# A change to a kernel

A Trainium2 kernel in raw Bass for eight cores. Each change is traced through the code before it is run; then its result is given, and at the end why.

## The inputs

From the reference program:

~~~python
kernel_name = 'mk_hybrid_d1_jaxref_r4_1393a5'
~~~

The reference program's inputs, by name, type and shape, before any split over the cores:

~~~text
L0_attn_a_hidden_states: float32 [16, 1024, 256]
L0_attn_a_Wq: float32 [256, 256]
L0_attn_a_bq: float32 [256]
L0_attn_a_Wk: float32 [256, 256]
L0_attn_a_bk: float32 [256]
L0_attn_a_Wv: float32 [256, 256]
L0_attn_a_bv: float32 [256]
L0_attn_a_Wo: float32 [256, 256]
L0_attn_a_bo: float32 [256]
L0_attn_a_gru_const: float32 [1, 16, 1, 1]
L0_attn_a_gru_W: float32 [8, 16]
L0_attn_a_gru_b: float32 [8]
L0_attn_a_rel_embed: float32 [80, 16]
L0_attn_b_Wqa: float32 [256, 64]
L0_attn_b_Wqb: float32 [64, 256]
L0_attn_b_Wkva: float32 [256, 32]
L0_attn_b_Wkvb: float32 [32, 128]
L0_attn_b_Wout: float32 [256, 256]
L0_attn_b_bout: float32 [256]
L0_ffn_rhs: float32 [256, 256]
~~~

## The kernel

This version passes the check below. Parts that the changes do not touch are left out, as marked.

~~~python
from contextlib import ExitStack
import numpy as np
import concourse.bass as bass
from concourse import mybir
ALU = mybir.AluOpType
ACT = mybir.ActivationFunctionType
F32 = mybir.dt.float32
BF16 = mybir.dt.bfloat16
AX_X = mybir.AxisListType.X
CORES = 8
P = 128
N = 1024
# ... lines 13 to 152 left out
def wait_past(eng, sem, value):
    if value > 0:
        eng.wait_ge(sem, value)
def front_a(nc, a, ident, identb, eps, qw, rs, tabs, tabsb, skew, far_rows, rs_row, gall, q1, k1, kd1, g1, gate1, vt, B, shared,
# ... lines 157 to 162 left out
    def wait_parts_stored(eng, b):
        for j in range(QK):
            eng.wait_ge(s_qk_out[j], 16 * (b + 1))
        for m in range(KE):
            eng.wait_ge(s_kd_out[m], 16 * (b + 1))
    def wait_gates_stored(eng, b):
        eng.wait_ge(s_g_out, G_OUTS * 16 * (b + 1))
    def wait_stored(eng, b):
        wait_parts_stored(eng, b)
        wait_gates_stored(eng, b)
# ... lines 173 to 184 left out
        def sem(name):
            return nc.alloc_semaphore("fa_" + name)
# ... lines 187 to 635 left out
                        for t in range(VG):
                            at = (half * VG + t) * P
                            for k in range(KE):
                                i = pe.matmul(vg[half][:, t, 0:E + 2 * H], hT[:, k, at:at + P], wvg[:, k, :],
                                              start=(k == 0), stop=(k == KE - 1))
                        i.then_inc(s_v, 1)
                def project_qk(b, j):
                    pe.wait_ge(s_vt, 2 * b + 1)
                    wait_past(pe, s_ev, QK * b + j - 1)
                    w, m = j // KE, j % KE
                    for c in range(2):
                        for k in range(KE):
                            i = pe.matmul(qp[:, j % 2, c * BANK:(c + 1) * BANK], wqk[:, w, k, m * P:(m + 1) * P],
                                          hT[:, k, c * BANK:(c + 1) * BANK], start=(k == 0), stop=(k == KE - 1))
                    i.then_inc(s_qk, 1)
                def turn_weights():
                    pe.wait_ge(s_w, W_QUANT)
                    pe.wait_ge(s_vt, 2)
                    for k in range(KE):
                        for t in range(KE):
                            i = pe.transpose(wt_ps[:, k, t * P:(t + 1) * P], wquant[:, t, k * P:(k + 1) * P], identb[:])
                    i.then_inc(s_wt, 1)
                def turn_gates(b):
                    pe.wait_ge(s_gp, GATE * (b + 1))
                    pe.wait_ge(s_vt, 2 * (b + 1))
                    for t in range(NT):
                        pe.transpose(gate_tp[:, t * P // BANK, t * P % BANK:t * P % BANK + P], z[:, 3, t, :], ident[:])
                        i = pe.transpose(gtp[0:3 * H, t * P:(t + 1) * P], gs[:, t].rearrange("p s h -> p (s h)"), identb[:])
                    i.then_inc(s_gt, 1)
                table_rows()
                pe.wait_ge(w_in, 16 * W_LOADS)
                for b in range(B):
                    turn_h(b)
                    project_v_gates(b)
                    project_qk(b, 0)
                    project_qk(b, 1)
                    if b == 0:
                        turn_weights()
                    project_qk(b, 2)
                    turn_gates(b)
                    project_qk(b, 3)
    return Front(load_tables, wait_parts_stored, wait_stored)
def attend(nc, tag, B, life, ident, identb, q, k, values, o, inverse, shared, early, pending, far=None, selectors=None):
    causal = far is None
    KG = 1 if causal else G
    K0 = SH_ROW + 3
    KT = K0 if causal else K_FAR
    with ExitStack() as ctx:
        def sb(name, shape, dt):
            return ctx.enter_context(nc.sbuf_tensor(tag + name, shape, dt))
        def sem(name):
            return ctx.enter_context(nc.semaphore(tag + name))
        prob = sb("prob", [P, 2, G, N], F32)
        QA = [early[0] if n == 0 else sb(f"QA{n}", [K0 if causal else K_ODD, G, N], BF16) for n in range(SETS)]
        KA = [early[1] if n == 0 else sb(f"KA{n}", [KT, KG, N], BF16) for n in range(SETS)]
        if not causal:
            DA = [early[3] if n == 0 else sb(f"DA{n}", [P, G, N // 2], BF16) for n in range(SETS)]
            above = sb("above", [P, 2, N // 2], F32)
        OS, rows01, maskb = shared.out, shared.rows01, shared.maskb
        mx = sb("mx", [P, 2, G, NT], F32)
        mrest = sb("mrest", [P, G * NT], F32)
        mparts = sb("mparts", [P, 3, G * NT], BF16)
        mT = sb("mT", [3 * G * NT, P], BF16)
        ROW = G * N // P
        den, iden, iparts = shared.den, shared.iden, shared.iparts
        if not causal:
            kd, g1, gate, far_rows, gall, tabs, tabsb, (bf16_tables_in, f32_tables_in) = far
            table_landed = 16 * P // STRIP
            gates = sb("gates", [P, G, N], F32)
            near = sb("near", [P, 2, NEAR], F32)
            DGB = shared.item[:].rearrange("p k n -> p (k n)").bitcast(BF16).rearrange("p (t g c) -> p t g c", t=NT, g=G)
        sc = ctx.enter_context(nc.psum_tensor(tag + "sc", [P, 2, N], F32))
        mp = ctx.enter_context(nc.psum_tensor(tag + "mp", [P, 2, BANK], F32))
        op = ctx.enter_context(nc.psum_tensor(tag + "op", [P, N], F32))
        mtp = mp[:, 1, :].bitcast(BF16)
        s_set = sem("prepared")
        s_ones = sem("ones")
        s_select_in = None if causal else sem("selectors_in")
        s_select = None if causal else sem("selectors_bf16")
        s_masked = sem("later_keys_cleared") if causal else None
# ... lines 716 to 721 stand in the diff
        s_exp = sem("exp_done")
        PV_0 = 2
        s_pv = sem("key_block_summed")
        s_max_mm = sem("max_scores_ready")
        MAX_0 = 2
        s_max = sem("max_done")
        s_m = sem("max_parts")
        M_STEPS = 5 if causal else 4
        s_mt = sem("max_transposed")
        s_mT = sem("max_copied")
        s_sh = [sem(f"shift_in{n}") for n in range(SETS)]
        OS_0 = 1
        s_os = life.enter_context(nc.semaphore(tag + "out_copied"))
        O_0 = G * 16
        s_o = life.enter_context(nc.semaphore(tag + "out_stored"))
        DEN_0 = 16
        s_den = life.enter_context(nc.semaphore(tag + "sums_in"))
        s_item = life.enter_context(nc.semaphore(tag + "first_item_in"))
        s_inv = life.enter_context(nc.semaphore(tag + "inverse_steps"))
        I_0 = 3 * 16
        s_i = life.enter_context(nc.semaphore(tag + "inverses_stored"))
        PROD_0 = 1
        s_prod = None if causal else sem("near_products")
        NEAR_0 = 2
        s_near = None if causal else sem("near_added")
        s_gates = [None if causal else sem(f"gates_in{n}") for n in range(2)]
        s_dgb = None if causal else sem("gate_diagonals_bf16")
        FIRST_BANKS = 8
        loads = 13 if causal else 18
        early_loads = loads + (1 if causal else 2)
        last = B * HG
        todo_s = score_units(causal)
        todo_m = max_units() if causal else [(i, (g,), 0, N) for i in range(NT) for g in range(G)]
        SU, MU = len(todo_s), len(todo_m)
        assert MU % 2 == 0 and SU % 2 == 0
        through = [sum(u[0] <= j for u in todo_s) for j in range(NT)]
        max_through = [sum(u[0] <= i for u in todo_m) for i in range(NT)]
        steps = []
        for u, (j, heads, _) in enumerate(todo_s):
            of_block = through[j] - (through[j - 1] if j > 0 else 0)
            share = u - (through[j] - of_block)
            lo = P * (j - 1) if causal else 0
            at = [lo + (N - lo) // P * part // of_block * P for part in (share, share + 1)]
            steps.append((u, j - 1, *at) if j > 0 else (u, None, 0, 0))
        tail = P * (NT - 1) if causal else 0
        quarter = max(P, (N - tail) // 4)
        steps += [(None, NT - 1, lo, lo + quarter) for lo in range(tail, N, quarter)]
        width = [(len(todo_s[u][1]) * (N - todo_s[u][2]) if u is not None else 0) + 4 * (hi - lo)
                 for u, _, lo, hi in steps]
        max_width = [len(u[1]) * (u[3] - u[2]) + 64 for u in todo_m]
        done = [sum(width[:i + 1]) / sum(width) for i in range(len(steps))]
        max_done = [sum(max_width[:m]) / sum(max_width) for m in range(MU)]
        TURN_AT = max(i for i in range(len(steps)) if done[i] <= 1 - LEAD[causal])
        behind = range(TURN_AT + 2, len(steps))
        EARLY = sum(m < 1 - done[TURN_AT + 1] for m in max_done)
        plan = [[] for _ in steps]
        for m in range(MU):
            if m < EARLY:
                plan[behind[m * len(behind) // EARLY]].append((2, m))
            else:
                share = (max_done[m] - max_done[EARLY]) / (1 - max_done[EARLY]) * done[TURN_AT]
                plan[next(i for i in range(len(steps)) if done[i] > share)].append((1, m))
        def planned(i, b, hg):
            units = []
            for ahead, m in plan[i]:
                if not (isinstance(b, int) and b * HG + hg + ahead >= last):
                    nb, nh = following(b, hg) if ahead == 1 else following(*following(b, hg))
                    units.append((b * HG + hg + ahead, nb, nh, m))
            return units
        def visit(eng, turn):
            if B > 1:
                for b in range(B - 1):
                    for hg in range(HG):
                        turn(b, hg, False)
            for hg in range(HG):
                turn(B - 1, hg, hg == HG - 1)
        def score_view(u, heads, lo):
            w = N - lo
            if len(heads) == 1:
                return sc[:, u % 2, lo:].unsqueeze(1)
# ... lines 802 to 807 left out
        def pair_banks(n, u):
            at = u % 4 if n == 0 else 0
            both = mp if at == 0 else (op[:] if at == 3 else sc[:, at - 1]).rearrange("p (k c) -> p k c", k=2)
            return both[:, 0], both[:, 1]
# ... lines 812 to 817 left out
        def invert(vec, n, step):
# ... lines 819 to 822 left out
            elif step == 1:
                vec.wait_ge(s_inv, 5 * n + 1)
                vec.tensor_copy(iparts[:, 0], iden[:, 0]).then_inc(s_inv, 1)
            elif step == 2:
                vec.wait_ge(s_inv, 5 * n + 2)
                vec.tensor_tensor(iden[:, 1], iden[:, 0], iparts[:, 0], ALU.subtract).then_inc(s_inv, 1)
            elif step == 3:
                vec.wait_ge(s_inv, 5 * n + 3)
                vec.tensor_copy(iparts[:, 1], iden[:, 1]).then_inc(s_inv, 1)
            elif step == 4:
# ... lines 833 to 857 left out
        with nc.Block() as block:
            @block.sync
            def _(sp):
# ... lines 861 to 892 left out
                for s, start in ((s_exp, EXP_0), (s_pv, PV_0), (s_max, MAX_0), (s_os, OS_0), (s_o, O_0),
# ... lines 894 to 917 left out
                def turn(b, hg, final):
                    n = b * HG + hg
                    if not causal:
                        sp.wait_ge(s_prod, PROD_0 + SU * n)
                        load_gates(b, hg, 1)
                    if not (isinstance(b, int) and b == B - 1 and hg >= HG - 2):
                        b2, h2 = following(*following(b, hg))
                        if (b2, h2) == (B - 1, 0):
                            if causal:
                                pending.wait_stored(sp)
                            else:
                                pending.wait_stored(sp, B - 1)
                        if n > 0:
                            sp.wait_ge(s_pv, PV_0 + NT * n)
                        load(b2, h2)
                    store_inverse(sp, n)
                    if not causal and not final:
                        sp.wait_ge(s_prod, PROD_0 + SU * n + through[max(j for j in range(NT) if near_columns(j)[0] < BANK)])
                        load_gates(*following(b, hg), 0)
                    if not final:
                        shift(n + 1)
                    if n == last - 2:
                        sp.wait_ge(s_o, O_0 + G * 16 * HG)
                        sp.wait_ge(s_i, I_0 + 3 * 16 * (HG + 1))
                        sp.dma_start(shared.inv_sums, inverse[1].rearrange("q r n -> (q r) n")).then_inc(s_item, 16)
                        sp.dma_start(shared.item[:], o[0].rearrange("(k p) n -> p k n", p=P)).then_inc(s_item, 16)
                    if not final:
                        store_group(sp, b, hg)
                visit(sp, turn)
            @block.gpsimd
            def _(pool):
                def clear_later_keys(b, hg, final):
                    n = b * HG + hg
                    for j in range(NT):
                        pool.wait_ge(s_exp, EXP_0 + SU * n + through[j])
                        own = prob[:, j % 2, :, j * P:(j + 1) * P]
                        pool.affine_select(out=own, in_=own, pattern=[[0, G], [1, P]], compare_op=ALU.is_ge, fill=0.0,
                                           base=0, channel_multiplier=-1).then_inc(s_masked, 1)
                def diagonals(b, hg, t):
                    gate = gall[:, b, t, hg * G:(hg + 1) * G].unsqueeze(2).to_broadcast([P, G, P])
                    pool.tensor_tensor(DGB[:, t], ident[:].unsqueeze(1).to_broadcast([P, G, P]), gate,
                                       ALU.mult).then_inc(s_dgb, 1)
                def turn(b, hg, final):
                    n = b * HG + hg
                    after_next = None
                    if not (isinstance(b, int) and b == B - 1 and hg >= HG - 2):
                        after_next = following(*following(b, hg))
                    if b == 0:
                        pool.wait_ge(f32_tables_in[hg], table_landed)
                    for u, (j, (g,), _) in enumerate(todo_s):
                        lo, hi, place = near_columns(j)
                        if u == 0:
                            pool.wait_ge(s_gates[0], 16 * (n + 1))
                        if g == 0 and hi > BANK and near_columns(j - 1)[1] <= BANK:
                            pool.wait_ge(s_gates[1], 16 * (n + 1))
                        pool.wait_ge(s_near, NEAR_0 + SU * n + u - 1)
                        pool.tensor_tensor(near[:, u % 2, 0:hi - lo], gates[:, g, lo:hi], tabs[:, hg * G + g, place],
                                           ALU.mult).then_inc(s_prod, 1)
                        if g == G - 1 and j > 0 and after_next:
                            pool.wait_ge(s_max, MAX_0 + MU * (n + 1) + max_through[j - 1])
                            diagonals(*after_next, j - 1)
                    if after_next:
                        pool.wait_ge(s_max, MAX_0 + MU * (n + 1) + max_through[NT - 1])
                        diagonals(*after_next, NT - 1)
                if causal:
                    visit(pool, clear_later_keys)
                else:
                    for t in range(NT):
                        diagonals(0, 0, t)
                    for t in range(NT):
                        pool.wait_ge(s_max, MAX_0 + max_through[t])
                        diagonals(*following(0, 0), t)
                    visit(pool, turn)
            @block.scalar
            def _(act):
                def copy_out(n):
                    act.wait_ge(s_pv, PV_0 + NT * (n + 1))
                    act.wait_ge(s_o, O_0 + G * 16 * n)
                    act.wait_ge(s_den, DEN_0 + 16 * n)
                    if n == 0 and not causal:
# ... lines 998 to 1003 stand in the diff
                def odd_after(n, u):
                    if u == 0:
                        odd_above(n, 0)
                    if u + 1 < MU:
                        odd_above(n, u + 1)
                def turn(b, hg, final):
                    n = b * HG + hg
                    for i, (u, *_) in enumerate(steps):
                        maxima = [] if causal else planned(i, b, hg)
                        for m in maxima[:2]:
                            odd_after(m[0], m[3])
                        if u is not None:
                            j, heads, lo = todo_s[u]
                            if causal:
                                act.wait_ge(s_scores, SU * n + u + 1)
                            else:
                                act.wait_ge(s_near, NEAR_0 + SU * n + u + 1)
                            act.wait_ge(s_pv, PV_0 + NT * n + j - 1)
                            act.activation(prob[:, j % 2, heads[0]:heads[-1] + 1, lo:], score_view(u, heads, lo),
                                           ACT.Exp).then_inc(s_exp, 1)
                        for m in maxima[2:]:
                            odd_after(m[0], m[3])
                    copy_out(n)
                if not causal:
                    for u in range(MU):
                        odd_after(0, u)
                    for u in range(EARLY):
                        odd_after(1, u)
                    pending.wait_parts_stored(act, B - 1)
                visit(act, turn)
            @block.vector
# ... lines 1035 to 1043 stand in the diff
                        return
                    vec.reduce_max(mx[:, lo // BANK, heads[0]:heads[-1] + 1, i],
                                   max_bank(n, u)[:, 0:len(heads) * (hi - lo)].rearrange("p (g c) -> p g c", g=len(heads)),
                                   AX_X).then_inc(s_max, 1)
                def shift_parts(n):
                    flat = mx[:, 0].rearrange("p g i -> p (g i)")
                    vec.wait_ge(s_max, MAX_0 + MU * (n + 1))
                    if causal:
                        vec.tensor_tensor(mx[:, 0, :, NT // 2:], mx[:, 0, :, NT // 2:], mx[:, 1, :, NT // 2:],
                                          ALU.max).then_inc(s_m, 1)
                        vec.wait_ge(s_m, M_STEPS * n + 1)
                    if not isinstance(n, int) or n > 0:
                        vec.wait_ge(s_mT, n)
                    vec.tensor_scalar(mparts[:, 0], flat, -1.0, None, ALU.mult).then_inc(s_m, 1)
                    vec.wait_ge(s_m, M_STEPS * (n + 1) - 3)
                    vec.scalar_tensor_tensor(out=mrest[:], in0=flat, scalar=-1.0, in1=mparts[:, 0],
                                             op0=ALU.mult, op1=ALU.subtract).then_inc(s_m, 1)
                    vec.wait_ge(s_m, M_STEPS * (n + 1) - 2)
                    vec.tensor_copy(mparts[:, 1], mrest[:]).then_inc(s_m, 1)
                    vec.wait_ge(s_m, M_STEPS * (n + 1) - 1)
                    vec.tensor_tensor(mparts[:, 2], mrest[:], mparts[:, 1], ALU.subtract).then_inc(s_m, 1)
                def copy_turned(n):
                    vec.wait_ge(s_mt, n + 1)
                    vec.tensor_copy(mT[:], mtp[0:3 * G * NT, 0:P]).then_inc(s_mT, 1)
                if not causal:
                    for n in range(1, SETS):
                        vec.memset(DA[n][SH_ROW:], 0.0).then_inc(s_zero, 1)
                vec.memset(den[:], 1.0).then_inc(s_ones, 1)
                vec.wait_ge(s_ones, 1)
                for u in range(MU):
                    max_unit(0, u)
                shift_parts(0)
                copy_turned(0)
                if not causal:
                    vec.wait_ge(s_select_in, 32)
                    vec.tensor_copy(shared.iselb[:].rearrange("r k p -> r (k p)"), OS[0:3 * H, 0:KE * P]).then_inc(s_select, 1)
                    vec.tensor_copy(maskb[:], OS[:, KE * P:(KE + 1) * P]).then_inc(s_select, 1)
                for u in range(EARLY):
                    max_unit(1, u)
                def add_near(n, u):
                    lo, hi, _ = near_columns(todo_s[u][0])
                    vec.wait_ge(s_scores, SU * n + u + 1)
                    vec.wait_ge(s_prod, PROD_0 + SU * n + u + 1)
                    vec.tensor_tensor(sc[:, u % 2, lo:hi], sc[:, u % 2, lo:hi], near[:, u % 2, 0:hi - lo],
                                      ALU.add).then_inc(s_near, 1)
                def turn(b, hg, final):
                    n = b * HG + hg
                    for i, (u, *_) in enumerate(steps):
                        maxima = planned(i, b, hg)
                        if len(maxima) > 1:
                            m = maxima.pop(0)
                            max_unit(m[0], m[3])
                        if not causal and u is not None:
                            add_near(n, u)
                        for m in maxima:
                            max_unit(m[0], m[3])
                        invert(vec, n, i - SU // 2)
                        if not final and i == TURN_AT:
                            shift_parts(n + 1)
                        if not final and i == TURN_AT + 1:
                            vec.wait_ge(s_sh[n % SETS], 48 * (n // SETS + 1))
                            copy_turned(n + 1)
                visit(vec, turn)
            @block.tensor
            def _(pe):
                def pieces(pairs):
                    seen, cuts = set(), []
                    for lo, hi, how in pairs:
                        for c0, c1 in cut([], lo, hi):
                            cuts.append((c0, c1, how, c0 // BANK not in seen))
                            seen.add(c0 // BANK)
                    return cuts
                def scores(n, hg, u):
                    at = n % SETS
                    j, heads, first = todo_s[u]
                    keys = slice(j * P, (j + 1) * P)
                    pe.wait_ge(s_exp, EXP_0 + SU * n + u - 1)
                    if causal:
                        for g in heads:
                            base, opens = 0, True
                            if len(heads) > 1:
                                per_bank = len(heads) // 2
                                base = g % len(heads) // per_bank * BANK + g % per_bank * (N - first) - first
                                opens = g % per_bank == 0
                            for c0, c1 in cut([], base + first, base + N):
                                i = pe.matmul(sc[:, u % 2, c0:c1], KA[at][0:K0, 0, keys],
                                              QA[at][0:K0, g, c0 - base:c1 - base], start=opens, stop=True,
                                              skip_group_check=True)
                    else:
                        g = heads[0]
                        split = near_columns(j)[0]
                        todo = [(0, split, K_FAR), (split, N, K_NEAR)]
                        for c0, c1, rows, opens in pieces(todo):
                            i = pe.matmul(sc[:, u % 2, c0:c1], KA[at][0:rows, g, keys], QA[at][0:rows, g, c0:c1],
                                          start=opens, stop=True, skip_group_check=True)
                    i.then_inc(s_scores, 1)
                def bias(bank, i, g, hg, odd):
                    c0, c1 = max(0, P * i - BEFORE), min(N, P * (i + 1) + BEFORE)
                    at = c0 - P * i + BEFORE
                    head = hg * G + g
                    x = pe.matmul(bank[:, c0 // 2:c1 // 2], DGB[:, i, g, :], tabsb[:, head, at + odd:at + c1 - c0:2],
                                  start=False, stop=True, skip_group_check=True)
                    if c1 < N and not odd:
                        x = pe.matmul(bank[:, c1 // 2:], DGB[:, i, g, :],
                                      tabsb[:, head, NEAR:NEAR + 1].to_broadcast([P, (N - c1) // 2]),
                                      start=False, stop=True, skip_group_check=True)
                    return x
                def differences(n, u):
# ... lines 1152 to 1161 stand in the diff
                def pair_scores(n, hg, u):
                    i, (g,), *_ = todo_m[u]
                    if u == 0:
                        if n < HG:
                            pe.wait_ge(bf16_tables_in[hg], table_landed)
                        if n > 0:
                            pe.wait_ge(s_mT, n)
                        differences(n, 0)
                        bias(pair_banks(n, 0)[1], i, g, hg, 1).then_inc(s_diff, 1)
                    if n == 0:
                        wait_past(pe, s_max, MAX_0 + u - 3)
                    else:
                        pe.wait_ge(s_max, MAX_0 + MU * n + u)
                    at = n % SETS
                    even = pair_banks(n, u)[0]
                    pe.matmul(even, QA[at][0:EVEN_ROWS, g, i * P:(i + 1) * P], KA[at][0:EVEN_ROWS, g, 0::2],
                              start=True, stop=True, skip_group_check=True)
                    if u + 1 < MU:
                        differences(n, u + 1)
                    bias(even, i, g, hg, 0).then_inc(s_max_mm, 1)
                    if u + 1 < MU:
                        i, (g,), *_ = todo_m[u + 1]
                        bias(pair_banks(n, u + 1)[1], i, g, hg, 1).then_inc(s_diff, 1)
                def max_scores(n, hg, u):
                    if not causal:
                        pair_scores(n, hg, u)
                        return
                    at = n % SETS
                    i, heads, lo, hi = todo_m[u]
                    bank = max_bank(n, u)
                    pe.wait_ge(s_max, MAX_0 + MU * n + max(u - (FIRST_BANKS if n == 0 else 2) + 1, 1 - MAX_0))
                    if u in (0, 1) and n == 1:
                        pe.wait_ge(s_mT, 1)
                    elif u == 1 and (not isinstance(n, int) or n > 0):
                        pe.wait_ge(s_mT, n)
                    for g in heads:
                        base = (g - heads[0]) * (hi - lo) - lo
                        x = pe.matmul(bank[:, base + lo:base + hi], QA[at][0:K0, g, i * P:(i + 1) * P],
                                      KA[at][0:K0, 0, lo:hi], start=(g == heads[0]), stop=True, skip_group_check=True)
                        if hi == (i + 1) * P:
                            x = pe.matmul(bank[:, base + hi - P:base + hi], identb[:], maskb[:], start=False,
                                          stop=True, skip_group_check=True)
                    x.then_inc(s_max_mm, 1)
                def turn_maxima(n):
                    pe.wait_ge(s_m, M_STEPS * (n + 1))
                    pe.transpose(mtp[0:3 * G * NT, 0:P], mparts[:].rearrange("p s m -> p (s m)"), identb[:]).then_inc(s_mt, 1)
                pe.wait_ge(early[2], 16 * early_loads)
                for u in range(MU):
                    max_scores(0, 0, u)
                turn_maxima(0)
                pe.wait_ge(s_set, 16 * (SETS - 1) * (1 if causal else 2))
                pe.wait_ge(s_ld[1], 16 * loads)
                for u in range(EARLY):
                    max_scores(1, 1, u)
                def sums(n, b, hg, j, lo, hi):
                    if causal:
                        pe.wait_ge(s_masked, NT * n + j + 1)
                    else:
                        pe.wait_ge(s_exp, EXP_0 + SU * n + through[j])
                    if j == 0 and lo == 0:
                        pe.wait_ge(s_os, OS_0 + n)
                    for g in range(G):
                        head = hg if causal else hg * G + g
                        for c0, c1 in cut([], lo, hi):
                            x = pe.matmul(op[VW * g:VW * g + VS, c0:c1], values[:, b, j, head, :],
                                          prob[:, j % 2, g, c0:c1], start=(j == 0 and c0 % BANK == 0),
                                          stop=(j == NT - 1), tile_position=(0, VW * g), skip_group_check=True)
                    if hi == N:
                        x.then_inc(s_pv, 1)
                def turn(b, hg, final):
                    n = b * HG + hg
                    pe.wait_ge(s_sh[n % SETS], 48 * (n // SETS + 1))
                    for i, (u, j, lo, hi) in enumerate(steps):
                        maxima = planned(i, b, hg)
                        if maxima and maxima[0][3] == 0:
                            coming = maxima[0][0]
                            early_one = 1 if coming % SETS == 0 else 0
                            pe.wait_ge(s_ld[coming % SETS], 16 * loads * (coming // SETS + 1 - early_one))
                        if len(maxima) > 1:
                            m = maxima.pop(0)
# ... lines 1242 to 1260 left out
        def sem(name):
            return ctx.enter_context(nc.semaphore(tag + name))
# ... lines 1263 to 1792 left out
~~~

## The check

Each version is built for the chip and then run in the instruction-level simulator with its race detector on. The run must end, and the outputs must be finite and agree with the reference within bounds. A version can fail by a data race, a semaphore race, a deadlock, NaN or inf, wrong values, a read of memory that it has not written, or a refusal by the build. The simulator fills memory that was never written with NaN and refuses most reads of bytes that still belong to an earlier tile.

## Change 1, to the kernel above

~~~diff
--- before.py
+++ after.py
@@ -716,6 +716,15 @@
         s_zero = None if causal else sem("difference_rows_cleared")
         s_diff = None if causal else sem("odd_less_even_ready")
         s_above = None if causal else sem("odd_above_even")
+        s_above_dve = None if causal else sem("odd_above_even_by_vector")
+        OWN = 4
+        def above_by_vector(u):
+            return u % OWN == OWN - 1
+        def wait_above(eng, unit):
+            if above_by_vector(unit):
+                wait_past(eng, s_above_dve, (unit + 1) // OWN)
+            else:
+                wait_past(eng, s_above, unit + 1 - (unit + 1) // OWN)
         s_ld = [sem(f"group_in{n}") for n in range(SETS)]
         s_scores = sem("scores_ready")
         EXP_0 = 2
@@ -998,6 +1007,8 @@
                         act.wait_ge(s_select, 2)
                     act.activation(OS[:], op[:], ACT.Copy).then_inc(s_os, 1)
                 def odd_above(n, u):
+                    if above_by_vector(u):
+                        return
                     act.wait_ge(s_diff, MU * n + u + 1)
                     act.wait_ge(s_max, MAX_0 + MU * n + u - 1)
                     act.activation(above[:, u % 2], pair_banks(n, u)[1], ACT.Relu).then_inc(s_above, 1)
@@ -1035,9 +1046,16 @@
             def _(vec):
                 def max_unit(n, u):
                     i, heads, lo, hi = todo_m[u]
-                    vec.wait_ge(s_max_mm, MU * n + u + 1)
-                    if not causal:
-                        vec.wait_ge(s_above, MU * n + u + 1)
+                    if causal:
+                        vec.wait_ge(s_max_mm, MU * n + u + 1)
+                    else:
+                        if above_by_vector(u):
+                            vec.wait_ge(s_diff, MU * n + u + 1)
+                            vec.wait_ge(s_max, MAX_0 + MU * n + u - 1)
+                            vec.tensor_scalar(above[:, u % 2], pair_banks(n, u)[1], 0.0, None,
+                                              ALU.max).then_inc(s_above_dve, 1)
+                        vec.wait_ge(s_max_mm, MU * n + u + 1)
+                        wait_above(vec, MU * n + u)
                         vec.tensor_tensor_reduce(out=above[:, u % 2], in0=pair_banks(n, u)[0], in1=above[:, u % 2],
                                                  scale=1.0, scalar=LOWEST, op0=ALU.add, op1=ALU.max,
                                                  accum_out=mx[:, 0, heads[0], i:i + 1]).then_inc(s_max, 1)
@@ -1152,10 +1170,10 @@
                     i, (g,), *_ = todo_m[u]
                     if u % G == 0:
                         pe.wait_ge(s_dgb, NT * n + i + 1)
-                    if n == 0:
-                        wait_past(pe, s_above, u - 3)
-                    else:
-                        pe.wait_ge(s_above, MU * n + u)
+                    if n > 0:
+                        wait_above(pe, MU * n + u - 1)
+                    elif u > 3:
+                        wait_above(pe, u - 4)
                     at = n % SETS
                     pe.matmul(pair_banks(n, u)[1], QA[at][EVEN_ROWS:K_ODD, g, i * P:(i + 1) * P],
                               DA[at][EVEN_ROWS:K_ODD, g, :], start=True, stop=True, skip_group_check=True)
~~~

### Trace

1. Hunks in order.
   - Hunk 1 adds semaphore `s_above_dve`, `OWN = 4`, `above_by_vector` and `wait_above`.
   - Hunk 2 makes the ScalarE `odd_above` skip units with u % 4 == 3.
   - Hunk 3 has VectorE write `above[:, u % 2]` from `pair_banks(n, u)[1]` for those units. It also replaces the `s_above` wait with `wait_above`.
   - Hunk 4 changes PE's guard before `differences` to `wait_above` of unit MU*n+u-1, or of u-4 for n = 0.

2. Counting. NT = N/P = 8 and MU = NT*G, so MU is a multiple of 8. `VW * g` tile positions and `3 * G * NT` partitions suggest G = 4 and MU = 32. The global index MU*n+u therefore has the same remainder mod 4 as u, so `wait_above(vec, MU * n + u)` and `above_by_vector(u)` choose the same engine.
   - Unit 0 gives `s_above` 1-0 = 1, unit 2 gives 3-0 = 3, and unit 3 gives dve 4//4 = 1.
   - Unit 4 gives `s_above` 5-1 = 4, which is right since ScalarE has done 0, 1, 2, 4.
   - Unit 31 gives dve 8. Unit 32 (n=1, u=0) gives 33-8 = 25, against 24 ScalarE units in set 0 plus one.
   The counts match the increments, and each semaphore has one incrementing engine.

3. Is the new operand set legal? `vec.tensor_scalar(above[:, u % 2], pair_banks(n, u)[1], 0.0, None, ALU.max)` has one PSUM input of 512 fp32 and an F32 SBUF output [P, N//2] = 512 columns. The Trainium skill's PSUM page lets VectorE read PSUM and limits it to one PSUM tensor input, which holds here. max(x, 0) gives the value Relu gave. The form with one immediate and None is already used in `shift_parts`.

4. Does VectorE read the odd bank after PE has finished it? `vec.wait_ge(s_diff, MU * n + u + 1)`: PE increments `s_diff` once at unit 0 and once at the end of each `pair_scores(n, u)` for u+1. For u=3, value 4 comes from the last odd bias of unit 3. That increment sits on the final matmul, and the skill states that matmuls complete in program order. Ordered.

5. Is `above[:, 1]` free when VectorE writes it for u=3? The wait is `s_max` ≥ 2+3-1 = 4, so units 0 and 1 are reduced. Unit 1 was the last user of slot 1. For n=1, u=3 the value is 2+32+2 = 36, meaning units through 33. Right. Unit 5 on ScalarE needs `s_max` ≥ 2+4, so unit 3 is reduced, and slot 1 passes back safely.

6. Same-engine read after write: the reduce reads `above[:, u % 2]` just written by VectorE. The skill's Vector page warns that DRAIN does not make this safe without a semaphore. The code waits with `wait_above(vec, MU * n + u)` on `s_above_dve` ≥ (unit+1)//4, raised by exactly that write. The semaphore closes it.

7. PE overwriting the odd bank. For n > 0 all units use mp bank 1. `differences(n, 4)` waits for unit 3, dve ≥ 8n+1, whose read is VectorE's. `differences(n, 3)` waits for unit 2, `s_above` ≥ 24n+3. For n = 0 the bank pair repeats every 4, and `differences(0, 7)` waits for unit 3, dve ≥ 1. `differences(0, 3)` needs no wait, since its pair is fresh. Right.

8. Set boundary: `differences(1, 0)` used to wait for `s_above` 32 and now waits for dve 8. Are the reads of sc and op banks from set 0 still ordered before later writers? PE also waits on `s_mT` ≥ 1, which follows `shift_parts(0)`, which follows `s_max` ≥ 34. Every reduce waited for its own `above`, so unit 30 by ScalarE is included.

9. Bank collisions while VectorE reads the odd bank of unit 3: PE may write `even`, which is the other half, so another bank. ScalarE reads unit 4's odd bank only after `s_diff` for unit 4. With n > 0 that follows PE's wait for unit 3; with n = 0 it is another pair. No bank is shared without an order.

10. Can a cycle form? PE in `pair_scores(n, 3)` calls `differences(n, 4)`, which for n > 0 waits for VectorE's `above` of unit 3 before it can raise `s_max_mm` for unit 3. VectorE does the `tensor_scalar` before `vec.wait_ge(s_max_mm, ...)`. It needs only `s_diff` of unit 3, raised at the end of `pair_scores(n, 2)`. No cycle inside a unit.

11. Across a step: VectorE runs the first maximum if there are two or more, then `add_near(n, u)`, then the rest. A single u=3 unit therefore sits behind `add_near`, which needs `s_scores` of this step. If PE issued that maximum before its scores, both would block. PE's printed start pops the first maximum under the same `len(maxima) > 1`, matching VectorE. The lines after it, 1242 to 1260, are left out. With the matching order, scores(i) is issued first, `add_near` runs, and VectorE reaches unit 3. Sums need only exponentials of earlier steps.

12. ScalarE in that step: `odd_after` at u=3 calls `odd_above(n, 4)` before Exp(i) and waits for `s_diff` of unit 4. That needs VectorE's unit 3, behind `add_near(i)`, which needs scores(i) and `s_prod`. Scores(i) waits for the exponential of i-2 and the pool product waits for near i-2, both already past. Exp(i) is not needed. It progresses.

13. Prologue: PE runs set 0, `turn_maxima(0)`, then EARLY units of set 1. VectorE runs them in the same order, and copies mT before set 1. ScalarE only skips entries. The last unit, 31, has no `differences(32)`, and its `above` is made by VectorE after `s_diff` from `pair_scores(n, 30)`. `invert` and `copy_turned` depend on earlier PE work or on `turn_maxima`, which must precede the `s_mT` wait at u=0. No new cycle shows.

14. Weighing: the riskiest new access is VectorE's `above` write followed by its in-place reduce, closed by `s_above_dve`. The remaining risk is PE now waiting for VectorE within a unit, closed by the matching issue order as far as it is printed. One more semaphore is small against the 256 on the core, of which some are reserved, though the total is not printed. A pass is expected.

Verdict before the run: it passes the check (chance of passing: 84 in 100).

### Result

The version passed the check. It also gave the right result on a Trainium2 chip.

## Why change 1 passed

A near version deadlocked:

~~~text
DeadlockException: Deadlock detected!
simulate(): machine quiescent with 46 timeline(s) still parked — deadlock:
  core 0 I-1118: parked on SemWait { wait: SyncWait { sync_type: semaphore, id: 145, ant_name: Some("Anear_added"), wait_mode: sem_ge_imm, wait_value: Some(4), wait_reg: None }, receive_overhead_ns: 35 }
  core 0 I-1827: parked on SemWait { wait: SyncWait { sync_type: semaphore, id: 121, ant_name: Some("Aodd_less_even_ready"), wait_mode: sem_ge_imm, wait_value: Some(37), wait_reg: None }, receive_overhead_ns: 4 }
[cut]
~~~

From that version to this one:

~~~diff
--- before.py
+++ after.py
@@ -1047,6 +1047,7 @@
                 def max_unit(n, u):
                     i, heads, lo, hi = todo_m[u]
-                    vec.wait_ge(s_max_mm, MU * n + u + 1)
-                    if not causal:
+                    if causal:
+                        vec.wait_ge(s_max_mm, MU * n + u + 1)
+                    else:
                         if above_by_vector(u):
                             vec.wait_ge(s_diff, MU * n + u + 1)
@@ -1054,4 +1055,5 @@
                             vec.tensor_scalar(above[:, u % 2], pair_banks(n, u)[1], 0.0, None,
                                               ALU.max).then_inc(s_above_dve, 1)
+                        vec.wait_ge(s_max_mm, MU * n + u + 1)
                         wait_above(vec, MU * n + u)
                         vec.tensor_tensor_reduce(out=above[:, u % 2], in0=pair_banks(n, u)[0], in1=above[:, u % 2],
~~~

The code decides it. For n > 0 every unit's odd bank is the second half of `mp`. In `pair_scores(n, 3)` PE calls `differences(n, 4)`, which runs `wait_above(pe, MU * n + u - 1)` before its matmul. This waits for VectorE's copy of unit 3, and only afterwards can `bias(even, i, g, hg, 0).then_inc(s_max_mm, 1)` fire for unit 3. VectorE must therefore copy unit 3 before it waits on that unit's `s_max_mm`. This version does so: `tensor_scalar` waits on `s_diff`, raised at the end of `pair_scores(n, 2)`, and on `s_max` for units VectorE has already reduced.

The near version kept `vec.wait_ge(s_max_mm, MU * n + u + 1)` on top, so PE and VectorE waited on each other. With MU = 32, its message of `Aodd_less_even_ready` at 37 is 32 + 4 + 1, ScalarE's `odd_above(1, 4)`, whose `s_diff` PE never raised. `Anear_added` at 4 is then likely Pool at u = 3, starved because VectorE never reached its next `add_near`. The printed message does not show the PE and VectorE waits. Set 0 is safe even there, because PE waits four units back. The `tensor_scalar` result is ordered before the in-place reduce by `s_above_dve`.

The trace in hindsight. The forecast was right. Step 10 decided it, finding that VectorE copies before `vec.wait_ge(s_max_mm, ...)`. Three statements are too narrow. Step 10, "It needs only `s_diff` of unit 3": the copy also waits for `s_max` ≥ MAX_0 + MU*n + 2, which is 36 for n = 1 and is met by VectorE's own earlier reductions. Step 11, "Sums need only exponentials of earlier steps": `sums` also waits `pe.wait_ge(s_os, OS_0 + n)` at j == 0 and lo == 0. Step 12, "the pool product waits for near i-2": Pool also waits for `s_gates`, and between key blocks it waits for `s_max` ≥ MAX_0 + MU*(n+1) + max_through[j-1], the next set's maxima, before it makes the next product. None of these changes the finding. Step 2's G = 4 was a guess, which the 37 supports. Steps 11, 12 and 14 rested on PE's left-out lines for the order in a step; the pass shows no deadlock there in this run.

To carry over. When part of a bank's evacuation moves to the engine that also consumes the unit's final result, check that it evacuates before waiting for that result whenever the producer needs the evacuation in order to finish the unit.
